# A change to a kernel

A Trainium2 kernel in Tile for eight cores. Each change is traced through the code before it is run; then its result is given, and at the end why.

## The inputs

From the reference program:

~~~python
kernel_name = 'mk_hybrid_d1_jaxref_r8_64d692'
~~~

The reference program's inputs, by name, type and shape, before any split over the cores:

~~~text
L0_attn_a_x: bfloat16 [16, 256, 128]
L0_attn_a_wq: bfloat16 [128, 128]
L0_attn_a_bq: bfloat16 [128]
L0_attn_a_wk: bfloat16 [128, 128]
L0_attn_a_bk: bfloat16 [128]
L0_attn_a_wv: bfloat16 [128, 128]
L0_attn_a_bv: bfloat16 [128]
L0_attn_a_wo: bfloat16 [128, 128]
L0_attn_a_bo: bfloat16 [128]
L0_attn_b_W_qkv: bfloat16 [128, 384]
L0_attn_b_b_qkv: bfloat16 [384]
L0_attn_b_W_proj: bfloat16 [128, 128]
L0_attn_b_b_proj: bfloat16 [128]
L0_ffn_Wr: bfloat16 [128, 8]
L0_ffn_Wg: bfloat16 [8, 128, 512]
L0_ffn_Wu: bfloat16 [8, 128, 512]
L0_ffn_Wd: bfloat16 [8, 512, 128]
~~~

## The kernel

This version passes the check below. Parts that the changes do not touch are left out, as marked.

~~~python
import math
import numpy as np
import ml_dtypes
from contextlib import ExitStack
from concourse import mybir
import concourse.bass as bass
import concourse.tile as tile
F32 = mybir.dt.float32
BF = mybir.dt.bfloat16
ALU = mybir.AluOpType
ACTF = mybir.ActivationFunctionType
AX = mybir.AxisListType
ALL = ("core_a", "core_b", "hbm")
DEPTH_SCALE = 1.0 / math.sqrt(12)
SAFE = 60.0
# ... lines 16 to 20 left out
def kernel(tc, ins, outs):
# ... lines 22 to 24 left out
    V, S, T, G = nc.vector, nc.scalar, nc.tensor, nc.gpsimd
    st = ExitStack()
    with st:
        cst = st.enter_context(tc.tile_pool(name="cst", bufs=1))
        wk = st.enter_context(tc.tile_pool(name="wk", bufs=2))
        ps = st.enter_context(tc.tile_pool(name="ps", bufs=1, space=bass.MemoryType.PSUM))
        def psum(shape, dt, tag, name):
            return ps.tile(shape, dt, tag=tag, bufs={"s": 4, "po": 1, "m": 2, "y": 1}[tag], name=name)
        def after(a, b):
            tc.add_manual_dep(a.ins, b.ins.name,
                              mybir.DependencyInfo(mybir.DependencyClass.NoSync, mybir.DependencyReason.DATA),
                              reason="order")
        x_nat = cst.tile([128, 4, 128], BF, name="x_nat")
        wA = cst.tile([128, 4, 128], BF, name="wA")
        bqk = cst.tile([128, 6], BF, name="bqk")
        bbc = cst.tile([128, 4, 128], BF, name="bbc")
        kk = np.arange(128)
        tri = (kk[:, None] <= kk[None, :]).astype(np.float32)
        mr = np.stack([kk // 8 % 4 == r for r in range(4)] + [kk // 32 == g for g in range(4)], axis=1)
        c_bf = np.concatenate([
            np.eye(128), mr, kk[:, None] // 8 == kk[None, :] // 8, tri, tri, np.ones((128, 128)),
            np.tile(np.arange(1, 129)[None, :], (128, 1)), (tri - 1.0) * 30000.0, (tri - 1.0) * 30000.0,
        ], axis=1).astype(ml_dtypes.bfloat16)
        c_bd = nc.inline_tensor(c_bf, name="c_bf")
        cb = cst.tile([128, 1032], BF, name="cb")
        ident = cb[:, 0:128]
        triU = cb[:, 264:392]
        tri2 = cb[:, 264:520]
        onesm = cb[:, 520:648]
        iota = cb[:, 648:776]
        neg2 = cb[:, 776:1032]
        def xload(b):
            nc.sync.dma_start(x_nat[:, 2 * b:2 * b + 2, :], x_in[b, :, :].rearrange("(t p) c -> p t c", p=128))
        def bload(i, ap):
            nc.sync.dma_start(bbc[:, i, :], ap.rearrange("(o c) -> o c", o=1).to_broadcast([128, 128]))
# ... lines 60 to 72 stand in the diff
        nc.sync.dma_start(wA[:, 3, :], ins["L0_attn_a_wo"][:, :])
        x_prm = cst.tile([128, 2, 256], BF, name="x_prm")
        nc.sync.dma_start(x_prm[:], x_in[:, :, :].rearrange("b (p u) c -> p b (u c)", u=2))
        bload(1, ins["L0_attn_a_bo"][:])
        cload(4, ins["L0_attn_a_bo"][:])
        wg = cst.tile([128, 8, 512], BF, name="wg")
        wu = cst.tile([128, 8, 512], BF, name="wu")
        wd = cst.tile([128, 8, 4, 128], BF, name="wd")
        for e in range(8):
            nc.sync.dma_start(wg[:, e, :], ins["L0_ffn_Wg"][e, :, :])
            nc.sync.dma_start(wu[:, e, :], ins["L0_ffn_Wu"][e, :, :])
            nc.sync.dma_start(wd[:, e, :, :], ins["L0_ffn_Wd"][e, :, :].rearrange("(p j) c -> p j c", j=4))
        wB = cst.tile([128, 384], BF, name="wB")
        nc.sync.dma_start(wB[:], ins["L0_attn_b_W_qkv"][:, :])
        wp = cst.tile([128, 128], BF, name="wp")
        nc.sync.dma_start(wp[:], ins["L0_attn_b_W_proj"][:, :])
        bqkvb = ins["L0_attn_b_b_qkv"]
        nc.sync.dma_start(bqk[:, 2:4], bqkvb[0:256].rearrange("(i c) -> c i", c=128))
# ... lines 91 to 98 stand in the diff
        mhalf = cst.tile([128, 4], F32, name="mhalf")
        PTs = [cst.tile([128, 16, 512], BF, name="PT%d" % b) for b in range(2)]
        qgz = cst.tile([128, 4, 256], BF, name="qgz")
        G.memset(qgz[:], 0.0)
        pzs = []
        for i in range(9):
            pz = psum([128, 512], F32, "s", "pz")
            T.matmul(pz[:], dumi[:, 0:128], dumi[:], start=True, stop=True)
        onesf = cst.tile([1, 128], F32, name="onesf")
        onesc = cst.tile([128, 1], F32, name="onesc")
        vaug = cst.tile([128, 4, 16, 9], BF, name="vaug")
        okf = cst.tile([128, 16], F32, name="okf")
        okt = okf[:, 8:16]
        resb = cst.tile([128, 2, 256], F32, name="resb")
        res = cst.tile([128, 2, 256], F32, name="res")
        cf = cst.tile([128, 264], F32, name="cf")
        mskf = cf[:, 128:132]
        mskg = cf[:, 132:136]
        identf = cf[:, 0:128]
        blkf = cf[:, 136:264]
        bqs = cst.tile([128, 1], F32, name="bqs")
        def early_consts():
            V.memset(mhalf[:], -0.5)
            V.memset(PTs[0][:, :, 0:128], 0.0)
            V.memset(onesf[:], 1.0)
            V.memset(onesc[:], 1.0)
            V.memset(vaug[:, :, :, 8:9], 1.0)
            V.memset(okf[:], 1.0)
        def mid_consts():
            V.tensor_copy(cf[:], cb[:, 0:264])
            V.tensor_scalar(bqs[:], bqk[:, 0:1], 1.0 / math.sqrt(8.0), None, ALU.mult)
        bqb = cst.tile([128, 1], F32, name="bqb")
# ... lines 131 to 136 stand in the diff
                pc = psum([128, 8], F32, "m", "pc")
                T.matmul(pc[:], onesm, wr[:], start=True, stop=True)
                V.scalar_tensor_tensor(wrc[:], pc[:], -1.0 / 128.0, wr[:], ALU.mult, ALU.add)
            pt = psum([128, 128], BF, "m", "ptw")
# ... lines 141 to 200 stand in the diff
            T.matmul(pq[:, 0, :], Wq, xT[:], start=True, stop=True)
# ... lines 202 to 217 stand in the diff
                    rows = slice(32 * g, 32 * g + 32)
                    S.activation(qg[rows, g, :], pq[rows, 0, :], ACTF.Identity, bias=bqf[rows], scale=qs)
            else:
# ... lines 221 to 256 stand in the diff
            V.tensor_copy(fs[:, 1:2], pb[:, 0:1])
            V.tensor_scalar(okf[:, 4 + b:5 + b], pb[:, 1:2], SAFE * SAFE, fs[:, 1:2], ALU.mult, ALU.is_ge)
            yield
        def xlog(b, kind):
# ... lines 261 to 267 stand in the diff
            px = psum([128, 3, 8], F32, "m", "pxl")
            for u in range(2):
                lh = xT[:].rearrange("c (p u) -> c u p", u=2)[:, u, :] if kind == "a" else xT[:, u * 128:(u + 1) * 128]
                T.matmul(px[:, u, :], lh, wr[:], start=True, stop=True)
            T.matmul(px[:, 2, :], bqk[:, i:i + 1].to_broadcast([128, 128]), wrc[:], start=True, stop=True)
# ... lines 273 to 406 stand in the diff
                    T.matmul(pg[:, e:e + 1], GG[:, t, e, :], cw[:, t, e:e + 1], start=(t == 0), stop=(t == 1))
            V.tensor_scalar(gt[:], pg[:], 0.5 * DEPTH_SCALE, None, ALU.mult)
            yield
            for hf in range(2):
                es = slice(4 * hf, 4 * hf + 4)
                pS = psum([128, 4, 2, 128], BF, "m", "pS")
                for e in range(4):
                    for t in range(2):
                        T.transpose(pS[:, e, t, :], GG[:, t, 4 * hf + e, :], ident)
                S.copy(ST[:, es, :], pS[:].rearrange("p e t c -> p e (t c)"))
                yield
            mx = wk.tile([128, 4], F32, tag="mxp", name="mxp")
            V.tensor_reduce(mx[:, 0:1], pm[:], AX.XY, ALU.max)
            V.tensor_reduce(mx[:, 1:3].unsqueeze(2), sel[:], AX.X, ALU.add)
            V.tensor_tensor(mx[:, 3:4], mx[:, 1:2], mx[:, 2:3], ALU.max)
            k = (2 if fi == 0 else 6) + b
# ... lines 423 to 524 stand in the diff
            ng = [sl.tile([128, 128], BF, name="ng%d" % i) for i in range(2)]
            V.tensor_scalar(ng[0][:], triU, 1.0, -NEG, ALU.subtract, ALU.mult)
            V.tensor_tensor(ng[1][:], triU, ident, ALU.subtract)
            V.tensor_scalar(ng[1][:], ng[1][:], 1.0, -NEG, ALU.subtract, ALU.mult)
            nm = [sl.tile([128, 2, 128], BF, name="nm%d" % i) for i in range(2)]
            for i in range(2):
                V.memset(nm[i][:], 0.0)
            big8 = sl.tile([128, 4, 8], F32, name="big8")
            V.memset(big8[:], 3.0e38)
            def ln(bt):
                n = len(bt)
                st6 = sl.tile([128, n, 6], F32, name="s_st6")
                mv = sl.tile([128, n, 2], F32, name="s_mv")
                for i, t in enumerate(bt):
                    V.bn_stats(st6[:, i, :], rv[:, t, :])
                for i, t in enumerate(bt):
                    V.bn_aggr(mv[:, i, :], st6[:, i, :])
                ve = sl.tile([128, n], F32, name="s_ve")
                V.tensor_scalar_add(ve[:], mv[:, :, 1], 1e-5)
                rs = sl.tile([128, n], F32, name="s_rs")
                G.tensor_tensor(rs[:], ve[:], mhalf[:, 0:n], ALU.pow)
                xn = sl.tile([128, n, 128], BF, name="s_xn")
                for i, t in enumerate(bt):
                    V.tensor_scalar(xn[:, i, :], rv[:, t, :], mv[:, i, 0:1], rs[:, i:i + 1], ALU.subtract, ALU.mult)
                pt = psum([128, n, 128], BF, "m", "s_pt")
                for i in range(n):
                    T.transpose(pt[:, i, :], xn[:, i, :], ident)
                xT = sl.tile([128, n * 128], BF, name="s_xT")
                V.tensor_copy(xT[:], pt[:].rearrange("p n c -> p (n c)"))
                return xT
            def attn(b, kind):
                bt = [2 * b, 2 * b + 1]
                xT = ln(bt)
                if kind == "a":
                    Wq, Wk, Wv, Wout = (wA[:, i, :] for i in range(4))
                    i0 = 0
                else:
                    Wq, Wk, Wv, Wout = wB[:, 0:128], wB[:, 128:256], wB[:, 256:384], wp[:]
                    i0 = 2
                bq, bk = bqk[:, i0:i0 + 1], bqk[:, i0 + 1:i0 + 2]
                bv, bo = bbc[:, i0, :], bbc[:, i0 + 1, :]
                pq = psum([128, 2, 256], F32, "m", "s_pq")
                T.matmul(pq[:, 0, :], Wq, xT[:], start=True, stop=True)
                T.matmul(pq[:, 1, :], Wk, xT[:], start=True, stop=True)
                kf = sl.tile([128, 256], BF, name="s_kf")
                V.tensor_scalar(kf[:], pq[:, 1, :], bk, None, ALU.add)
                k4 = sl.tile([128, 4, 256], BF, name="s_k4")
                for r in range(4):
                    V.tensor_scalar(k4[:, r, :], kf[:], mskf[:, r:r + 1], None, ALU.mult)
                qT = sl.tile([128, 256], BF, name="s_qT")
                q32 = sl.tile([128, 256], F32, name="s_q32")
                V.tensor_scalar(q32[:], pq[:, 0, :], bq, None, ALU.add)
                if kind == "a":
                    V.tensor_scalar(qT[:], q32[:], 1.0 / math.sqrt(8.0), None, ALU.mult)
                else:
                    sq = sl.tile([128, 256], F32, name="s_sq")
                    fr = sl.tile([128, 2], F32, name="s_fr")
                    V.tensor_tensor_reduce(sq[:], q32[:], q32[:], 1.0, 0.0, ALU.mult, ALU.add, fr[:, 0:1])
                    V.tensor_reduce(fr[:, 1:2], xT[:], AX.X, ALU.add, apply_absolute_value=True)
                    pf = psum([128, 512], F32, "m", "s_pf")
                    T.matmul(pf[:, 0:1], blkf, fr[:, 0:1], start=True, stop=True)
                    T.matmul(pf[0:1, 128:256], fr[:, 1:2], identf, start=True, stop=True)
                    im = sl.tile([1, 2], F32, name="s_im")
                    V.reduce_max(im[:, 0:1], pf[0:1, 128:256], axis=AX.X)
                    V.tensor_scalar(im[:, 1:2], im[:, 0:1], im[:, 0:1], 0.25, ALU.mult, ALU.mult)
                    T.matmul(pf[:, 256:257], onesf[:], im[:, 1:2], start=True, stop=True)
                    fs = sl.tile([128, 3], F32, name="s_fs")
                    V.tensor_copy(fs[:, 0:1], pf[:, 0:1])
                    V.tensor_scalar(fs[:, 1:2], pf[:, 256:257], fs[:, 0:1], None, ALU.mult)
                    G.tensor_tensor(fs[:, 2:3], fs[:, 1:2], mhalf[:, 0:1], ALU.pow)
                    V.tensor_scalar(qT[:], q32[:], fs[:, 2:3], None, ALU.mult)
                pv = psum([128, 2, 128], F32, "m", "s_pv")
                for i in range(2):
                    T.matmul(pv[:, i, :], xT[:, i * 128:(i + 1) * 128], Wv, start=True, stop=True)
# ... lines 599 to 601 left out
                for h in range(16):
                    g, r = h // 4, h % 4
                    rows = slice(32 * g, 32 * g + 32)
                    p1 = psum([128, 2, 2, 128], F32, "s", "s_p1")
# ... lines 606 to 623 left out
                PT = PTs[b]
                for h in range(16):
                    g, r = h // 4, h % 4
                    rows = slice(32 * g, 32 * g + 32)
                    p2 = psum([128, 2, 2, 128], F32, "s", "s_p2")
                    hs = ident[:, h:h + 1].to_broadcast([128, 128])
                    for kt in range(2):
                        for qt in range(2):
                            qs = slice(qt * 128, (qt + 1) * 128)
# ... lines 633 to 639 left out
                po = psum([128, 2, 16, 9], F32, "po", "s_po")
# ... lines 641 to 652 left out
                aT = sl.tile([128, 2, 128], BF, name="s_aT")
                V.tensor_copy(aT[:], pa[:])
                pr = psum([128, 2, 128], F32, "m", "s_pr")
# ... lines 656 to 659 left out
            def ffn(dst):
                bt = [0, 1, 2, 3]
                xT = ln(bt)
                pl = psum([128, 4, 8], F32, "m", "s_pl")
                for t in bt:
                    T.matmul(pl[:, t, :], xT[:, t * 128:(t + 1) * 128], wr[:], start=True, stop=True)
                lg = sl.tile([128, 4, 8], F32, name="s_lg")
                V.tensor_copy(lg[:], pl[:])
                t8 = sl.tile([128, 4, 8], F32, name="s_t8")
# ... lines 669 to 674 left out
                sel = sl.tile([128, 4, 8], F32, name="s_sel")
                V.tensor_tensor(sel[:], lr[:], lg[:], ALU.not_equal)
                ld = sl.tile([128, 4, 8], F32, name="s_ld")
                V.tensor_tensor(ld[:], lg[:], t8[:, :, 0:1].to_broadcast([128, 4, 8]), ALU.subtract)
                ex = sl.tile([128, 4, 8], F32, name="s_ex")
                S.activation(ex[:], ld[:], ACTF.Exp)
                V.tensor_tensor(ex[:], ex[:], sel[:], ALU.mult)
                sm = sl.tile([128, 8], F32, name="s_sm")
# ... lines 683 to 686 left out
                py = psum([128, 4, 128], F32, "y", "s_py")
                for e in range(8):
# ... lines 689 to 693 left out
                    for j in range(4):
                        pg = psum([128, 512], F32, "s", "s_pg")
# ... lines 696 to 719 left out
        with tc.If(okr < OKMIN, preferred_fallthrough_block=False):
            with tc.tile_pool(name="sl", bufs=1) as sl:
                slow_path(sl)
        every = cst.tile([128, 8, 512], BF, name="every")
        with tc.collective(replica_groups=[list(range(8))], shared_outs=[every[:]], sems=1) as cc:
            (recv,) = cc.sems
            cc.remote_dma_broadcast_einops(every[:], mine[:].rearrange("p b c -> p (b c)"), remote_sem=recv, repeat="R p f -> S p R f")
# ... lines 727 to 729 left out
~~~

## The check

Each version is built for the chip and then run in the instruction-level simulator with its race detector on. The run must end, and the outputs must be finite and agree with the reference within bounds. A version can fail by a data race, a semaphore race, a deadlock, NaN or inf, wrong values, a read of memory that it has not written, or a refusal by the build. The simulator fills memory that was never written with NaN and refuses most reads of bytes that still belong to an earlier tile. Tile gives a tile its slot at its first write; tiles of one tag take their slots in the order in which the code first writes them, while other ready work may be reordered; a deadlock over slots is found when the kernel is built.

## Change 1, to the kernel above

~~~diff
--- before.py
+++ after.py
@@ -60,13 +60,13 @@
         def cload(i, ap):
             nc.sync.dma_start(bqk[:, i:i + 1], ap.rearrange("(c o) -> c o", o=1))
         xload(0)
+        xload(1)
         nc.scalar.dma_start(cb[:], c_bd[:, :])
         nc.sync.dma_start(wA[:, 1, :], ins["L0_attn_a_wk"][:, :])
         nc.scalar.dma_start(wA[:, 0, :], ins["L0_attn_a_wq"][:, :])
         cload(0, ins["L0_attn_a_bq"][:])
         nc.scalar.dma_start(wA[:, 2, :], ins["L0_attn_a_wv"][:, :])
         cload(1, ins["L0_attn_a_bk"][:])
-        xload(1)
         bload(0, ins["L0_attn_a_bv"][:])
         wr = cst.tile([128, 8], BF, name="wr")
         nc.sync.dma_start(wr[:], ins["L0_ffn_Wr"][:, :])
@@ -91,8 +91,9 @@
         bload(2, bqkvb[256:384])
         bload(3, ins["L0_attn_b_b_proj"][:])
         cload(5, ins["L0_attn_b_b_proj"][:])
+        man = tc.manual_schedule(engines={mybir.EngineType.PE, mybir.EngineType.Activation, mybir.EngineType.DVE})
+        man.__enter__()
         dumi = cst.tile([128, 512], BF, name="dumi")
-        DVE = mybir.EngineType.DVE
         V.memset(dumi[:], 0.0)
         dumo = cst.tile([128, 2], F32, name="dumo")
         S.activation(dumo[:, 0:1], dumi[:, 0:1], ACTF.Exp)
@@ -131,6 +132,26 @@
         ww = cst.tile([128, 2, 8], BF, name="ww")
         wrc = cst.tile([128, 8], BF, name="wrc")
         xls = [cst.tile([128, 2, 8], F32, name="xls%d" % b) for b in range(2)]
+        C = [dict(), dict()]
+        def stats(src):
+            st6 = wk.tile([128, 2, 6], F32, tag="st6", bufs=4, name="st6")
+            mv = wk.tile([128, 2, 2], F32, tag="mv", bufs=4, name="mv")
+            for i in range(2):
+                V.bn_stats(st6[:, i, :], src[:, i, :])
+            for i in range(2):
+                V.bn_aggr(mv[:, i, :], st6[:, i, :])
+            ve = wk.tile([128, 2], F32, tag="ve", bufs=4, name="ve")
+            V.tensor_scalar_add(ve[:], mv[:, :, 1], 1e-5)
+            rs = wk.tile([128, 2], F32, tag="rs", bufs=4, name="rs")
+            G.tensor_tensor(rs[:], ve[:], mhalf[:, 0:2], ALU.pow)
+            return mv, ve, rs
+        def normalize(src, mv, rs):
+            xn = wk.tile([128, 2, 128], BF, tag="xn", name="xn")
+            for i in range(2):
+                V.tensor_scalar(xn[:, i, :], src[:, i, :], mv[:, i, 0:1], rs[:, i:i + 1], ALU.subtract, ALU.mult)
+            return xn
+        def rview(b):
+            return res[:, b, :].rearrange("p (u c) -> p u c", u=2)
         def router_weights(kind):
             i, Wout = (0, wA[:, 3, :]) if kind == "a" else (1, wp[:])
             if kind == "a":
@@ -141,60 +162,36 @@
             T.transpose(pt[:], Wout, ident)
             wt = wk.tile([128, 128], BF, tag="wt", name="wt")
             V.tensor_copy(wt[:], pt[:])
+            yield
             pw = psum([128, 8], F32, "m", "pww")
             T.matmul(pw[:], wt[:], wrc[:], start=True, stop=True)
             V.tensor_copy(ww[:, i, :], pw[:])
             yield
-        def stats(src, anchor=None):
-            st6 = wk.tile([128, 2, 6], F32, tag="st6", bufs=4, name="st6")
-            mv = wk.tile([128, 2, 2], F32, tag="mv", bufs=4, name="mv")
-            for i in range(2):
-                bs = V.bn_stats(st6[:, i, :], src[:, i, :])
-                if anchor is not None:
-                    after(bs, anchor)
-                V.bn_aggr(mv[:, i, :], st6[:, i, :])
-            ve = wk.tile([128, 2], F32, tag="ve", bufs=4, name="ve")
-            V.tensor_scalar_add(ve[:], mv[:, :, 1], 1e-5)
-            rs = wk.tile([128, 2], F32, tag="rs", bufs=4, name="rs")
-            G.tensor_tensor(rs[:], ve[:], mhalf[:, 0:2], ALU.pow)
-            return mv, ve, rs
-        def layernorm(src, anchor=None, mid=None):
-            mv, ve, rs = stats(src, anchor)
-            if mid is not None:
-                mid()
-            xn = wk.tile([128, 2, 128], BF, tag="xn", name="xn")
-            for i in range(2):
-                V.tensor_scalar(xn[:, i, :], src[:, i, :], mv[:, i, 0:1], rs[:, i:i + 1], ALU.subtract, ALU.mult)
+        def addb(b, kind):
+            src = x_prm if kind == "a" else res
+            i = 1 if kind == "a" else 3
+            G.tensor_tensor(resb[:, b, :].rearrange("p (u c) -> p u c", u=2), src[:, b, :].rearrange("p (u c) -> p u c", u=2),
+                            bbc[:, i, :].unsqueeze(1).to_broadcast([128, 2, 128]), ALU.add)
+        def w_of(kind):
+            if kind == "a":
+                return [wA[:, i, :] for i in range(4)] + [bqk[:, 0:1], bqk[:, 1:2], bbc[:, 0, :]]
+            return [wB[:, 0:128], wB[:, 128:256], wB[:, 256:384], wp[:], bqk[:, 2:3], bqk[:, 3:4], bbc[:, 2, :]]
+        def prep(b, kind):
+            c = C[b]
+            src = x_nat[:, 2 * b:2 * b + 2, :] if kind == "a" else rview(b)
+            Wq, Wk, Wv, Wout, bq, bk, bv = w_of(kind)
+            c["Wout"] = Wout
+            mv, ve, rs = stats(src)
+            c["ve"], c["rs"] = ve, rs
+            yield
+            xn = normalize(src, mv, rs)
+            yield
             pt = psum([128, 2, 128], BF, "m", "pt")
             for i in range(2):
                 T.transpose(pt[:, i, :], xn[:, i, :], ident)
             xT = wk.tile([128, 256], BF, tag="xT", name="xT")
             V.tensor_copy(xT[:], pt[:].rearrange("p n c -> p (n c)"))
-            return xT, ve, rs
-        C = [dict(), dict()]
-        def addb(b, kind):
-            src = x_prm if kind == "a" else res
-            i = 1 if kind == "a" else 3
-            G.tensor_tensor(resb[:, b, :].rearrange("p (u c) -> p u c", u=2), src[:, b, :].rearrange("p (u c) -> p u c", u=2),
-                            bbc[:, i, :].unsqueeze(1).to_broadcast([128, 2, 128]), ALU.add)
-            yield
-        def prep(b, kind):
-            c = C[b]
-            if kind == "a":
-                if b == 0:
-                    xT, ve, rs = layernorm(x_nat[:, 0:2, :], mid=mid_consts)
-                else:
-                    xT, ve, rs = layernorm(x_nat[:, 2:4, :], anchor=c["anchor"])
-                Wq, Wk, Wv, Wout = (wA[:, i, :] for i in range(4))
-                bq, bk = bqk[:, 0:1], bqk[:, 1:2]
-                bv = bbc[:, 0, :]
-            else:
-                xT, ve, rs = layernorm(res[:, b, :].rearrange("p (u c) -> p u c", u=2))
-                Wq, Wk, Wv, Wout = wB[:, 0:128], wB[:, 128:256], wB[:, 256:384], wp[:]
-                bq, bk = bqk[:, 2:3], bqk[:, 3:4]
-                bv = bbc[:, 2, :]
-            c["Wout"], c["xT"], c["Wv"], c["bv"] = Wout, xT, Wv, bv
-            c["ve"], c["rs"] = ve, rs
+            c["xT"] = xT
             yield
             pq = psum([128, 2, 256], F32, "m", "pq")
             T.matmul(pq[:, 1, :], Wk, xT[:], start=True, stop=True)
@@ -202,16 +199,19 @@
             qk = wk.tile([128, 2, 256], BF, tag="qk", name="qk")
             k4 = wk.tile([128, 4, 256], BF, tag="k4", name="k4")
             c["qk"], c["k4"] = qk, k4
-            V.tensor_scalar(qk[:, 1, :], pq[:, 1, :], bk, None, ALU.add)
             if kind == "a":
-                bqf, qs = bqs, 1.0 / math.sqrt(8.0)
+                bqf, qs, ms = bqs, 1.0 / math.sqrt(8.0), mskf
             else:
                 bqf, qs = bqb, 1.0
                 if b == 0:
                     V.tensor_copy(bqb[:], bq)
                 fr = wk.tile([128, 3], F32, tag="fr", name="fr")
+                fs = wk.tile([128, 8], F32, tag="fs", name="fs")
                 sq = wk.tile([128, 256], BF, tag="sq", name="sq")
+                im = wk.tile([1, 2], F32, tag="im", name="im")
+                V.tensor_reduce(fr[:, 2:3], xT[:], AX.X, ALU.add, apply_absolute_value=True)
                 S.activation(sq[:], pq[:, 0, :], ACTF.Square, bias=bqb[:], accum_out=fr[:, 0:1])
+            V.tensor_scalar(qk[:, 1, :], pq[:, 1, :], bk, None, ALU.add)
             if b == 0:
                 qg = qgz
                 for g in range(4):
@@ -221,36 +221,53 @@
                 qg = wk.tile([128, 4, 256], BF, tag="qg", bufs=1, name="qg")
                 V.tensor_scalar(qk[:, 0, :], pq[:, 0, :], bq, qs, ALU.add, ALU.mult)
             c["qg"] = qg
-            ms = mskf
+            yield
             if kind == "b":
-                V.tensor_reduce(fr[:, 2:3], xT[:], AX.X, ALU.add, apply_absolute_value=True)
                 pf = psum([128, 512], F32, "m", "pf")
-                T.matmul(pf[:, 0:1], blkf, fr[:, 0:1], start=True, stop=True)
                 T.matmul(pf[0:1, 128:256], fr[:, 2:3], identf, start=True, stop=True)
-                im = wk.tile([1, 2], F32, tag="im", name="im")
                 V.reduce_max(im[:, 0:1], pf[0:1, 128:256], axis=AX.X)
                 V.tensor_scalar(im[:, 1:2], im[:, 0:1], im[:, 0:1], 0.25, ALU.mult, ALU.mult)
+                yield
+                T.matmul(pf[:, 0:1], blkf, fr[:, 0:1], start=True, stop=True)
                 T.matmul(pf[:, 256:257], onesf[:], im[:, 1:2], start=True, stop=True)
-                fs = wk.tile([128, 8], F32, tag="fs", name="fs")
                 V.tensor_copy(fs[:, 0:1], pf[:, 0:1])
                 V.tensor_scalar(fs[:, 2:3], pf[:, 256:257], fs[:, 0:1], None, ALU.mult)
                 G.tensor_tensor(fs[:, 3:4], fs[:, 2:3], mhalf[:, 0:1], ALU.pow)
-                V.tensor_scalar(fs[:, 4:8], mskf, fs[:, 3:4], None, ALU.mult)
                 ms = fs[:, 4:8]
-                c["fr"], c["i4"] = fr, (im, pf, fs)
+                c["fr"], c["im"], c["fs"] = fr, im, fs
+                yield
+            pv = psum([128, 2, 128], F32, "m", "pv")
+            for i in range(2):
+                T.matmul(pv[:, i, :], xT[:, i * 128:(i + 1) * 128], Wv, start=True, stop=True)
+            if kind == "b":
+                V.tensor_scalar(ms, mskf, fs[:, 3:4], None, ALU.mult)
+            V.tensor_scalar(k4[:, 0, :], qk[:, 1, :], ms[:, 0:1], None, ALU.mult)
             if b == 1:
                 for g in range(4):
                     V.tensor_scalar(qg[:, g, :], qk[:, 0, :], mskg[:, g:g + 1], None, ALU.mult)
-            yield
-            for r in range(4):
-                c["k4i"] = V.tensor_scalar(k4[:, r, :], qk[:, 1, :], ms[:, r:r + 1], None, ALU.mult)
+            for r in range(1, 4):
+                V.tensor_scalar(k4[:, r, :], qk[:, 1, :], ms[:, r:r + 1], None, ALU.mult)
+            V.tensor_tensor(vaug[:, 2 * b:2 * b + 2, :, 0:8], pv[:].rearrange("p t (h d) -> p t h d", d=8),
+                            bv.rearrange("p (h d) -> p h d", d=8).unsqueeze(1).to_broadcast([128, 2, 16, 8]), ALU.add)
+            yield
+        def bound_a(b):
+            mq = wk.tile([128, 3], F32, tag="mq", name="mq")
+            qk = C[b]["qk"]
+            qs = C[b]["qg"][:].rearrange("p g c -> p (g c)") if b == 0 else qk[:, 0, :]
+            V.tensor_reduce(mq[:, 0:1], qs, AX.X, ALU.max, apply_absolute_value=True)
+            V.tensor_reduce(mq[:, 1:2], qk[:, 1, :], AX.X, ALU.max, apply_absolute_value=True)
+            V.tensor_tensor(mq[:, 2:3], mq[:, 0:1], mq[:, 1:2], ALU.mult)
+            yield
+            pm = psum([128, 1], F32, "m", "pmx")
+            T.matmul(pm[:], blkf, mq[:, 2:3], start=True, stop=True)
+            V.tensor_scalar(okf[:, b:b + 1], pm[:], SAFE, None, ALU.is_le)
             yield
         def bound_b(b):
             c = C[b]
-            qk, fr = c["qk"], c["fr"]
-            im, pf, fs = c["i4"]
+            qk, fr, im, fs = c["qk"], c["fr"], c["im"], c["fs"]
             sq = wk.tile([128, 256], BF, tag="sq", name="sq2")
             V.tensor_tensor_reduce(sq[:], qk[:, 1, :], qk[:, 1, :], 1.0, 0.0, ALU.mult, ALU.add, fr[:, 1:2])
+            yield
             pb = psum([128, 2], F32, "m", "pb")
             T.matmul(pb[:, 0:1], blkf, fr[:, 1:2], start=True, stop=True)
             T.matmul(pb[:, 1:2], onesf[:], im[:, 1:2], start=True, stop=True)
@@ -261,7 +278,8 @@
             c = C[b]
             xT, ve, rs = c["xT"], c["ve"], c["rs"]
             if kind == "a":
-                _, ve, rs = stats(x_prm[:, b, :].rearrange("p (u c) -> p u c", u=2), c["k4i"])
+                _, ve, rs = stats(x_prm[:, b, :].rearrange("p (u c) -> p u c", u=2))
+                yield
             i = 4 if kind == "a" else 5
             sd = wk.tile([128, 2], F32, tag="sd", name="sd")
             V.tensor_tensor(sd[:], ve[:], rs[:], ALU.mult)
@@ -273,134 +291,119 @@
             V.tensor_tensor(xls[b][:], px[:, 0:2, :], sd[:].unsqueeze(2).to_broadcast([128, 2, 8]), ALU.mult)
             V.tensor_tensor(xls[b][:], xls[b][:], px[:, 2:3, :].to_broadcast([128, 2, 8]), ALU.add)
             yield
-        def vproj(b, kind):
-            c = C[b]
-            xT, Wv, bv = c["xT"], c["Wv"], c["bv"]
-            pv = psum([128, 2, 128], F32, "m", "pv")
-            for i in range(2):
-                T.matmul(pv[:, i, :], xT[:, i * 128:(i + 1) * 128], Wv, start=True, stop=True)
-            V.tensor_tensor(vaug[:, 2 * b:2 * b + 2, :, 0:8], pv[:].rearrange("p t (h d) -> p t h d", d=8),
-                            bv.rearrange("p (h d) -> p h d", d=8).unsqueeze(1).to_broadcast([128, 2, 16, 8]), ALU.add)
-            yield
-        def scores(b, kind):
-            c = C[b]
-            k4, qg, PT = c["k4"], c["qg"], PTs[b]
-            c["exps"] = []
-            for r in range(4):
-                for g in range(4):
-                    h = 4 * g + r
-                    p2 = psum([128, 512], F32, "s", "p2")
-                    o = 128 if kind == "a" else 0
-                    pem = kind == "a" and b == 1
-                    if pem:
-                        T.matmul(p2[:, 128:384], ident, neg2, start=True, stop=False, skip_group_check=True)
-                    T.matmul(p2[:, o:256], k4[:, r, 128:256], qg[:, g, o:256], start=not pem, stop=True, skip_group_check=pem)
-                    T.matmul(p2[:, 256:512], k4[:, r, 0:128], qg[:, g, :], start=not pem, stop=True, skip_group_check=pem)
-                    c["exps"].append(S.activation(PT[:, h, o:512], p2[:, o:512], ACTF.Exp))
-                if kind == "a" and b == 0:
-                    eng = V
-                    d = PT[:].rearrange("p (g r) c -> p g r c", r=4)[:, :, r, 128:384]
-                    eng.tensor_tensor(d, d, tri2.unsqueeze(1).to_broadcast([128, 4, 256]), ALU.mult)
+        def attention(kind):
+            p2s = {}
+            o = 128 if kind == "a" else 0
+            def score(i):
+                c, h = C[i // 16], i % 16
+                g, r = h % 4, h // 4
+                k4, qg = c["k4"], c["qg"]
+                p2 = psum([128, 512], F32, "s", "p2")
+                p2s[i] = p2
+                pem = kind == "a"
+                if pem:
+                    T.matmul(p2[:, 128:384], ident, neg2, start=True, stop=False, skip_group_check=True)
+                T.matmul(p2[:, o:256], k4[:, r, 128:256], qg[:, g, o:256], start=not pem, stop=True, skip_group_check=pem)
+                T.matmul(p2[:, 256:512], k4[:, r, 0:128], qg[:, g, :], start=not pem, stop=True, skip_group_check=pem)
+            def pv(i):
+                b, h = i // 16, i % 16
+                h = 4 * (h % 4) + h // 4
+                c, PT = C[b], PTs[b]
+                if i % 16 == 0:
+                    c["po"] = psum([128, 2, 16, 9], F32, "po" if b == 0 else "y", "po")
+                for u in range(2):
+                    for kt in range(2):
+                        blk = PT[:, h, 256 * (1 - kt):256 * (2 - kt)]
+                        if kind == "a":
+                            lh = blk.rearrange("p (c w) -> p c w", w=2)[:, :, u]
+                        else:
+                            lh = blk[:, u * 128:(u + 1) * 128]
+                        T.matmul(c["po"][:, u, h, :], lh, vaug[:, 2 * b + kt, h, :], start=(kt == 0), stop=(kt == 1))
+            for i in range(3):
+                score(i)
+            for i in range(32):
+                h = 4 * (i % 4) + (i % 16) // 4
+                S.activation(PTs[i // 16][:, h, o:512], p2s.pop(i)[:, o:512], ACTF.Exp)
+                if i + 3 < 32:
+                    score(i + 3)
+                if i >= 1:
+                    pv(i - 1)
                 yield
-        def pv(b, kind):
-            c, PT = C[b], PTs[b]
-            po = psum([128, 2, 16, 9], F32, "po", "po")
-            c["po"] = po
-            for r in range(4):
-                for g in range(4):
-                    h = 4 * g + r
-                    for u in range(2):
-                        for kt in range(2):
-                            blk = PT[:, h, 256 * (1 - kt):256 * (2 - kt)]
-                            if kind == "a":
-                                lh = blk.rearrange("p (c w) -> p c w", w=2)[:, :, u]
-                            else:
-                                lh = blk[:, u * 128:(u + 1) * 128]
-                            T.matmul(po[:, u, h, :], lh, vaug[:, 2 * b + kt, h, :], start=(kt == 0), stop=(kt == 1))
-                yield
-        def fin(b, kind):
+            pv(31)
+            yield
+        def fin_route(b, fi):
             c = C[b]
             po = c["po"]
+            src = rview(b)
             rd = wk.tile([128, 2, 16], F32, tag="rd", name="rd")
             V.reciprocal(rd[:], po[:, :, :, 8])
             on = wk.tile([128, 2, 16, 8], BF, tag="on", name="on")
             V.tensor_tensor(on[:], po[:, :, :, 0:8], rd[:].unsqueeze(3).to_broadcast([128, 2, 16, 8]), ALU.mult)
-            i = 0 if kind == "a" else 1
+            yield
             pa = psum([128, 2, 128], BF, "m", "pa")
             for u in range(2):
                 T.transpose(pa[:, u, :], on[:, u].rearrange("p h d -> p (h d)"), ident)
             aT = wk.tile([128, 2, 128], BF, tag="aT", name="aT")
             V.tensor_copy(aT[:], pa[:])
+            yield
             pr = psum([128, 272], F32, "m", "pr")
             for u in range(2):
-                T.matmul(pr[:, 256 + 8 * u:264 + 8 * u], aT[:, u, :], ww[:, i, :], start=True, stop=True)
+                T.matmul(pr[:, 256 + 8 * u:264 + 8 * u], aT[:, u, :], ww[:, fi, :], start=True, stop=True)
             for u in range(2):
                 T.matmul(pr[:, u * 128:(u + 1) * 128], aT[:, u, :], c["Wout"], start=True, stop=True)
             lg = wk.tile([128, 2, 8], F32, tag="lg", name="lg")
-            c["lg"] = lg
             V.tensor_tensor(lg[:], xls[b][:], pr[:, 256:272].rearrange("p (u e) -> p u e", u=2), ALU.add)
-            V.tensor_tensor(res[:, b, :], resb[:, b, :], pr[:, 0:256], ALU.add)
-            yield
-        def bound_a(b):
-            qk = C[b]["qk"]
-            mq = wk.tile([128, 3], F32, tag="mq", name="mq")
-            qs = C[b]["qg"][:].rearrange("p g c -> p (g c)") if b == 0 else qk[:, 0, :]
-            i0 = V.tensor_reduce(mq[:, 0:1], qs, AX.X, ALU.max, apply_absolute_value=True)
-            i1 = V.tensor_reduce(mq[:, 1:2], qk[:, 1, :], AX.X, ALU.max, apply_absolute_value=True)
-            for i in (i0, i1):
-                after(i, C[1]["k4i"])
-            V.tensor_tensor(mq[:, 2:3], mq[:, 0:1], mq[:, 1:2], ALU.mult)
-            pm = psum([128, 1], F32, "m", "pmx")
-            T.matmul(pm[:], blkf, mq[:, 2:3], start=True, stop=True)
-            V.tensor_scalar(okf[:, b:b + 1], pm[:], SAFE, None, ALU.is_le)
-            yield
-        def route(b, fi):
-            c = C[b]
-            src = res[:, b, :].rearrange("p (u c) -> p u c", u=2)
-            pl = c["lg"]
             t8 = wk.tile([128, 2, 8], F32, tag="t8", name="t8")
             for t in range(2):
-                V.max(t8[:, t, :], pl[:, t, :])
+                V.max(t8[:, t, :], lg[:, t, :])
             sel = wk.tile([128, 2, 8], BF, tag="sel", name="sel")
-            V.tensor_tensor(sel[:], pl[:], t8[:, :, 1:2].to_broadcast([128, 2, 8]), ALU.is_ge)
+            V.tensor_tensor(sel[:], lg[:], t8[:, :, 1:2].to_broadcast([128, 2, 8]), ALU.is_ge)
+            V.tensor_tensor(res[:, b, :], resb[:, b, :], pr[:, 0:256], ALU.add)
+            yield
+            mv, ve, rs = stats(src)
             pp = psum([128, 2, 8], F32, "m", "pp")
             T.matmul(pp[:, 0, :], triU, sel[:, 0, :], start=True, stop=True)
             T.matmul(pp[:, 1, :], onesm, sel[:, 0, :], start=True, stop=False)
             T.matmul(pp[:, 1, :], triU, sel[:, 1, :], start=False, stop=True)
-            mv, ve, rs = stats(src)
-            yield
-            xn = wk.tile([128, 2, 128], BF, tag="xn", name="xn")
-            for i in range(2):
-                V.tensor_scalar(xn[:, i, :], src[:, i, :], mv[:, i, 0:1], rs[:, i:i + 1], ALU.subtract, ALU.mult)
-            pm = wk.tile([128, 2, 8], F32, tag="pm", name="pm")
+            pm = wk.tile([128, 2, 8], BF, tag="pm", name="pm")
             V.tensor_tensor(pm[:], pp[:], sel[:], ALU.mult)
-            sm = wk.tile([128, 2, 1], F32, tag="sm", name="sm")
-            V.tensor_tensor(sm[:], t8[:, :, 0:1], t8[:, :, 1:2], ALU.add)
-            ld = wk.tile([128, 2, 8], F32, tag="ld", name="ld")
-            V.scalar_tensor_tensor(ld[:], pl[:], 2.0, sm[:].to_broadcast([128, 2, 8]), ALU.mult, ALU.subtract)
-            yield
             GG = wk.tile([128, 2, 8, 128], BF, tag="GG", name="GG")
             xg = wk.tile([128, 8, 128], BF, tag="xg", name="xg")
             ST = wk.tile([128, 8, 256], BF, tag="ST", name="ST")
             gt = wk.tile([128, 8], F32, tag="gt", name="gt")
             c["rt"] = (xg, ST, gt)
-            for es in (slice(0, 2), slice(2, 4), slice(4, 8)):
-                n = es.stop - es.start
-                for e in range(es.start, es.stop):
-                    for t in range(2):
-                        V.tensor_scalar(GG[:, t, e, :], iota, pm[:, t, e:e + 1], None, ALU.is_equal)
-                px = psum([128, n, 128], F32, "m", "px")
+            def onehot(e0, e1):
+                n = e1 - e0
+                V.tensor_tensor(GG[:, :, e0:e1, :], iota.unsqueeze(1).unsqueeze(1).to_broadcast([128, 2, n, 128]),
+                                pm[:, :, e0:e1].unsqueeze(3).to_broadcast([128, 2, n, 128]), ALU.is_equal)
+            def gather(e0, e1):
+                px = psum([128, e1 - e0, 128], F32, "m", "px")
                 for t in range(2):
-                    T.matmul(px[:], xn[:, t, :], GG[:, t, es, :], start=(t == 0), stop=(t == 1))
-                S.copy(xg[:, es, :], px[:])
-                yield
-            th = wk.tile([128, 2, 8], F32, tag="th", name="th")
+                    T.matmul(px[:], xn[:, t, :], GG[:, t, e0:e1, :], start=(t == 0), stop=(t == 1))
+                S.copy(xg[:, e0:e1, :], px[:])
+            onehot(0, 2)
+            yield
+            xn = normalize(src, mv, rs)
+            onehot(2, 4)
+            yield
+            gather(0, 2)
+            yield
+            gather(2, 4)
+            onehot(4, 8)
+            sm = wk.tile([128, 2, 1], F32, tag="sm", name="sm")
+            V.tensor_tensor(sm[:], t8[:, :, 0:1], t8[:, :, 1:2], ALU.add)
+            ld = wk.tile([128, 2, 8], F32, tag="ld", name="ld")
+            V.scalar_tensor_tensor(ld[:], lg[:], 2.0, sm[:].to_broadcast([128, 2, 8]), ALU.mult, ALU.subtract)
             hr = wk.tile([128, 2], F32, tag="hr", name="hr")
             V.tensor_scalar(hr[:], rs[:], 0.5, None, ALU.mult)
+            yield
+            gather(4, 8)
+            th = wk.tile([128, 2, 8], F32, tag="th", name="th")
             for t in range(2):
                 S.activation(th[:, t, :], ld[:, t, :], ACTF.Tanh, scale=hr[:, t:t + 1])
             cw = wk.tile([128, 2, 8], BF, tag="cw", name="cw")
             V.scalar_tensor_tensor(cw[:], th[:], 1.0, sel[:], ALU.add, ALU.mult)
+            yield
             pg = psum([128, 8], F32, "m", "pgt")
             for e in range(8):
                 for t in range(2):
@@ -423,102 +426,119 @@
             V.tensor_scalar(okf[:, k:k + 1], mx[:, 0:1], float(CAP), None, ALU.is_le)
             V.tensor_scalar(okt[:, k - 2:k - 1], mx[:, 3:4], 2.0, None, ALU.is_le)
             yield
-        def experts(b, dst):
-            c = C[b]
-            xg, ST, gt = c["rt"]
-            py = psum([128, 2, 128], F32, "y", "py")
-            pe = psum([128, 4, 128], F32, "po", "pe")
-            c["silus"] = []
-            hhs = {}
-            def up(e):
+        def experts(dst):
+            sgs, hhs, pus, ybs, pys = {}, {}, {}, {}, {}
+            def up(i):
+                b, e = i // 8, i % 8
+                xg = C[b]["rt"][0]
                 pg = psum([128, 4, 128], F32, "s", "pg")
-                pu = psum([128, 4, 128], F32, "s", "pu")
+                pus[i] = psum([128, 4, 128], F32, "s", "pu")
                 for j in range(4):
                     T.matmul(pg[:, j, :], wg[:, e, j::4], xg[:, e, :], start=True, stop=True)
                 for j in range(4):
-                    T.matmul(pu[:, j, :], wu[:, e, j::4], xg[:, e, :], start=True, stop=True)
-                sg = wk.tile([128, 4, 128], BF, tag="sg", bufs=3, name="sg")
-                c["silus"].append(S.activation(sg[:], pg[:], ACTF.Silu))
-                hhs[e] = wk.tile([128, 4, 128], BF, tag="hh", bufs=4, name="hh")
-                V.tensor_tensor(hhs[e][:], sg[:], pu[:], ALU.mult)
-            def down(e):
+                    T.matmul(pus[i][:, j, :], wu[:, e, j::4], xg[:, e, :], start=True, stop=True)
+                sgs[i] = wk.tile([128, 4, 128], BF, tag="sg", bufs=3, name="sg")
+                S.activation(sgs[i][:], pg[:], ACTF.Silu)
+            def mul(i):
+                hhs[i] = wk.tile([128, 4, 128], BF, tag="hh", bufs=4, name="hh")
+                V.tensor_tensor(hhs[i][:], sgs.pop(i)[:], pus.pop(i)[:], ALU.mult)
+            def down(i):
+                b, e = i // 8, i % 8
+                gt = C[b]["rt"][2]
+                pe = psum([128, 128], F32, "s" if i >= 14 else ("po" if e % 2 == 0 else "m"), "pe")
+                hh = hhs.pop(i)
                 for j in range(4):
-                    T.matmul(pe[:, e % 4, :], hhs[e][:, j, :], wd[:, e, j, :], start=(j == 0), stop=(j == 3))
-                yb = wk.tile([128, 128], BF, tag="yb", bufs=4, name="yb")
-                S.activation(yb[:], pe[:, e % 4, :], ACTF.Copy, scale=gt[:, e:e + 1])
+                    T.matmul(pe[:], hh[:, j, :], wd[:, e, j, :], start=(j == 0), stop=(j == 3))
+                ybs[i] = wk.tile([128, 128], BF, tag="yb", bufs=5, name="yb")
+                S.activation(ybs[i][:], pe[:], ACTF.Copy, scale=gt[:, e:e + 1])
+            def scat(i):
+                b, e = i // 8, i % 8
+                ST = C[b]["rt"][1]
+                if e == 0:
+                    pys[b] = psum([128, 2, 128], F32, "y", "py")
+                yb = ybs.pop(i)
                 for u in range(2):
-                    T.matmul(py[:, u, :], ST[:, e, u * 128:(u + 1) * 128], yb[:], start=(e == 0 and u == 0), stop=(e == 7), skip_group_check=True)
-            up(0)
-            yield
-            for e in range(1, 8):
-                up(e)
+                    T.matmul(pys[b][:, u, :], ST[:, e, u * 128:(u + 1) * 128], yb[:], start=(e == 0 and u == 0), stop=(e == 7), skip_group_check=True)
+                if e == 7:
+                    V.tensor_tensor(dst[:, b, :], res[:, b, :], pys[b][:].rearrange("p u c -> p (u c)"), ALU.add)
+            for i in range(20):
+                if i < 16:
+                    up(i)
+                if 0 <= i - 1 < 16:
+                    mul(i - 1)
+                if 0 <= i - 2 < 16:
+                    down(i - 2)
+                if i < 16:
+                    if i >= 4:
+                        scat(i - 4)
+                elif i == 16:
+                    scat(12)
+                    scat(13)
+                elif i < 19:
+                    scat(i - 3)
                 yield
-                down(e - 1)
-                yield
-            down(7)
-            yield
-            V.tensor_tensor(dst[:, b, :], res[:, b, :], py[:].rearrange("p u c -> p (u c)"), ALU.add)
-            yield
         def run(*gens):
             for g in gens:
                 for _ in g:
                     pass
-        def chain(*gens):
-            for g in gens:
-                yield from g
-        def step(*gens):
-            for g in gens:
-                next(g, None)
+        def drive(main, plan, slots):
+            for i in range(slots):
+                for g, n in plan.get(i, ()):
+                    for _ in range(n):
+                        next(g, None)
+                next(main, None)
         mine = cst.tile([128, 2, 256], BF, name="mine")
-        pre = None
+        early_consts()
+        p0, p1 = prep(0, "a"), prep(1, "a")
+        next(p0)
+        mid_consts()
+        next(p1)
+        next(p0)
+        next(p0)
+        next(p1)
+        G.memset(PTs[1][:, :, 0:128], 0.0)
+        run(p0)
         for fi, kind in enumerate("ab"):
-            sc0, sc1 = scores(0, kind), scores(1, kind)
-            p0, p1 = pv(0, kind), pv(1, kind)
+            att = attention(kind)
+            addb(0, kind)
+            rw, xl0, xl1 = router_weights(kind), xlog(0, kind), xlog(1, kind)
+            bnd = bound_a if kind == "a" else bound_b
+            b0, b1 = bnd(0), bnd(1)
             if kind == "a":
-                with tc.manual_schedule(engines={DVE}):
-                    early_consts()
-                    run(prep(0, kind))
-                C[1]["anchor"] = C[0]["k4i"]
-                G.memset(PTs[1][:, :, 0:128], 0.0)
-                side = chain(vproj(0, kind), prep(1, kind), vproj(1, kind), router_weights(kind), addb(0, kind), xlog(0, kind),
-                             addb(1, kind), xlog(1, kind), bound_a(0))
+                plan = {2: [(p1, 1)], 4: [(p1, 1)], 6: [(p1, 1)], 8: [(rw, 1)], 10: [(rw, 1), (xl0, 1)], 12: [(xl1, 1), (xl0, 1)], 14: [(b0, 1), (xl1, 1)]}
             else:
-                side = chain(xlog(0, kind), prep(1, kind), vproj(1, kind), addb(1, kind), xlog(1, kind), bound_b(0))
-            step(sc0, side, side, side, sc0, side, p0, side, sc0, side, p0, side, sc0, p0, side)
-            run(side)
-            step(p0, p0)
-            r0 = chain(fin(0, kind), route(0, fi))
-            step(r0, r0, sc1, p1, r0, sc1, p1, r0, r0, sc1, p1, r0, sc1)
-            if pre is not None:
-                after(C[0]["exps"][0], pre)
-            after(C[1]["exps"][0], C[0]["exps"][-1])
-            dummy = S.activation(dumo[:, 1:2], dumi[:, 0:1], ACTF.Silu)
-            after(dummy, C[1]["exps"][-1])
+                p1 = prep(1, "b")
+                plan = {0: [(p1, 1)], 3: [(p1, 1)], 4: [(p1, 1)], 5: [(p1, 1)], 6: [(p1, 1)], 7: [(p1, 1)], 8: [(p1, 1), (rw, 1)], 9: [(p1, 1), (rw, 1)],
+                        11: [(xl0, 1)], 13: [(xl1, 1)], 15: [(b0, 1)]}
+            drive(att, plan, 17)
+            addb(1, kind)
+            run(xl0)
+            r0 = fin_route(0, fi)
+            plan = {0: [(r0, 1)], 2: [(r0, 1), (b0, 1)], 4: [(r0, 1)], 6: [(r0, 1)], 8: [(r0, 1)], 10: [(r0, 1)], 11: [(xl1, 1)], 12: [(r0, 1)], 13: [(b1, 1)], 15: [(b1, 1)]}
+            drive(att, plan, 16)
+            run(att, xl1)
+            S.activation(dumo[:, 1:2], dumi[:, 0:1], ACTF.Silu)
             dst = res if fi == 0 else mine
-            run(p1, r0)
-            x0 = experts(0, dst)
-            r1 = chain(fin(1, kind), route(1, fi))
+            r1 = fin_route(1, fi)
+            ex = experts(dst)
+            next(r0)
+            next(r1)
             if kind == "a":
-                r1 = chain(r1, bound_a(1))
+                p0 = prep(0, "b")
             else:
-                r1 = chain(r1, bound_b(1))
-            for _ in range(18):
-                step(r1, x0)
-            run(r1, x0)
-            after(C[0]["silus"][0], dummy)
-            x1 = experts(1, dst)
-            if kind == "a":
-                side = chain(prep(0, "b"), vproj(0, "b"), addb(0, "b"), router_weights("b"))
-            else:
-                side = iter(())
-            step(x1)
-            for _ in range(17):
-                step(x1, side)
-            run(x1, side)
-            after(C[1]["silus"][0], C[0]["silus"][-1])
-            if kind == "a":
-                pre = S.activation(dumo[:, 0:1], dumi[:, 0:1], ACTF.Exp)
-                after(pre, C[1]["silus"][-1])
+                p0 = iter(())
+            plan = {1: [(r0, 1), (r1, 1)], 2: [(r0, 1), (r1, 1)], 3: [(r0, 1), (r1, 1)], 4: [(r0, 1), (r1, 1)], 5: [(r0, 1), (r1, 1)], 6: [(r1, 1)], 7: [(r1, 1)],
+                    8: [(r1, 1)], 9: [(r1, 1)], 10: [(r1, 1)], 11: [(r1, 1)],
+                    13: [(p0, 1)], 14: [(p0, 1)], 15: [(p0, 1)], 16: [(p0, 1)], 17: [(p0, 1)], 18: [(p0, 1)], 19: [(p0, 1)]}
+            for i in range(20):
+                for g, n in plan.get(i, ()):
+                    for _ in range(n):
+                        next(g, None)
+                next(ex, None)
+                if i == 15 and kind == "a":
+                    S.activation(dumo[:, 0:1], dumi[:, 0:1], ACTF.Exp)
+            run(r0, r1, ex, p0)
+        man.__exit__(None, None, None)
         def slow_path(sl):
             rv = res[:].rearrange("p b (u c) -> p (b u) c", u=2)
             V.tensor_copy(rv, x_prm[:].rearrange("p b (u c) -> p (b u) c", u=2))
~~~

### Trace

1. The hunks in order.
 - Loads: `xload(1)` moves ahead of the `cb` load.
 - `tc.manual_schedule` is entered for PE, Activation and DVE before `dumi`; the name `DVE` goes.
 - Helpers: `stats` and `normalize` are split; `rview` and `w_of` are added.
 - `router_weights` gains a yield.
 - `prep` becomes staged (tag "m": `pt`, `pq`, `pf`, `pv`) and absorbs the V projection into `vaug`.
 - `bound_a`, `bound_b` and `xlog` gain yields.
 - `attention` replaces `scores` and `pv` (tag "s" 4 slots; `po` on tag "po" for b=0, "y" for b=1); b=0 is now masked by `neg2`.
 - `fin_route` merges `fin` and `route`; `pm` becomes BF and the one-hots become one `tensor_tensor`.
 - `experts` runs 16 items over both batches; `pe` takes "po", "m" or "s"; `yb` has 5 buffers.
 - New driver plans; `after` edges are dropped.

2. PSUM total. "s" 4, "po" 1, "m" 2, "y" 1 make 8 banks of 2 KiB, unchanged. `po` is 2*16*9*4 = 1152 bytes and `px` for four experts is 2048 bytes; each fits one bank. SBUF growth is one `yb` buffer of 256 bytes, while `pm` shrinks.

3. With three engines held to program order, can a slot wait form a cycle? It cannot if the emission order is itself a legal serial order, with never more live tiles of a tag than slots. Each tag is traced below.

4. Tag "s" in `attention`. `score(0..2)` fill three slots. Trip 0: exp 0 reads slot 0, `score(3)` takes the fourth. Trip 1: exp 1, then `score(4)` needs the slot of tile 0, whose exp came a trip earlier. Trip 16: exp 16, `score(19)`, `pv(15)`. Trip 28 issues `score(31)`; later trips issue none. `pv(31)` follows the loop. Every reader precedes the reusing write.

5. Is `k4` of batch 1 there for `score(16)`? That is trip 13. For "a", `prep` yields after stats, normalize, xT, qg and vaug: five steps. `p1` does two before the loop and one each at slots 2, 4, 6. For "b" there are seven steps, at slots 0, 3, 4, 5, 6, 7, 8; slot 9 finds it finished. `c["k4"]` is set and written by slot 8. Closed by the plan.

6. Tag "po" and "y". `drive(att, plan, 17)` runs trips 0 to 16, so `pv(15)` is issued before `r0`'s first step reads `po[:, :, :, 8]` in slot 0 of the second drive. `pv(16)` first writes "y" in trip 17. The two drives make 33 nexts, equal to 32 trip yields plus the final one, so `pv(31)` is issued before `next(r1)` reads it. `scat(0)` first writes `py` at i=4, after that read.

7. Tag "m". Nearly every tile is written and read inside one step. The exception is `pf`, held over a yield. In attention "b" it spans slots 6 to 7, where only the scores and pv run between. In experts "a", `p0` steps at 13 to 19: `pf` is born at 17 and finished at 18; between them `down(15)` takes "s" because of `i >= 14`. The last "m" `pe` is `down(13)` at i=15. Never more than two are live.

8. Experts, by hand. i=0: `up(0)` takes two "s". i=1: `up(1)` takes two more, `mul(0)` frees `pu` 0. i=2: `up(2)` needs `pg` 0 (Silu issued) and `pu` 0 (freed), `mul(1)`, `down(0)`. i=4: `scat(0)`. i=11: `scat(7)` adds into `dst` and frees "y"; `scat(8)` at i=12 takes it. i=16: `mul(15)`, `down(14)`, `scat(12)`, `scat(13)`. i=17: `down(15)`, `scat(14)`. i=18: `scat(15)`. All sixteen go through once. Live `yb` stays at or below 3 of 5, `hh` at most 2 of 4, `sg` 2 of 3.

9. Are routing results written before they are read? `fin_route` steps: 1 on, 2 aT, 3 res, 4 to 5 one-hots, 6 to 8 gathers, 9 gt, 10 and 11 ST, 12 checks. `r0` has seven steps in the second drive and the eighth before experts, so all `xg` for b=0 exists at `up(0)`. gt comes at slot 1 (needed by `down(0)`, i=2); ST at 2 and 3 (needed at 4). `r1` does step k+1 at slot k: gather(4,8) at 7 before `up(8)`; gt at 8 before `down(8)` at 10; ST at 9 and 10 before `scat(8)` at 12. Closed.

10. Second layer's input. `prep(0,"b")` first runs at slot 13, after `scat(7)` wrote `res[:, 0, :]` at 11. `prep(1,"b")` starts in the next loop pass, after `scat(15)`. The generators fetch `C[b]` lazily, but `c["Wout"]` is replaced only at 13, after `r0` used it. `qgz` is rewritten at slot 16, after the last score and `bound_a(0)`.

11. Masking of b=0. `neg2` starts columns 128:384, clearing the bank's bits and setting those columns. The next two matmuls have no start: 128:256 and 256:384 accumulate, 384:512 finds clear bits and overwrites. The Trainium skill's PSUM page states exactly this add-or-overwrite rule. Additive -30000 where `tri` is 0 makes exp 0, equal to the old product with `tri2`. Columns 0:128 of both `PTs` are zeroed by `early_consts` and `G.memset`.

12. Head mapping. `score` takes g = h%4, r = h//4; the exp writes head 4*(i%4)+(i%16)//4 = 4g+r; `pv` uses the same formula with `vaug`. Consistent. Each `po` group is start then stop back to back, so another group's clear in that bank does no harm. `py` starts only at e=0, u=0, and PE order is kept.

13. `pm` in BF. Counts reach at most 256, integers exact in bf16, so the comparison with `iota` and the CAP test keep their value. The new one-hot operands have free dims [2, n, 128]: three, within the three-pattern form the Trainium skill's page on DVE scalar operands names. The engine is DVE, all in SBUF.

14. `xlog` needs `wrc`: for "a", `router_weights` runs at slots 8 and 10, and `xl0` uses `wrc` at 12. `ww` is done at 10 ("a") or 9 ("b"), before `fin_route` step 3. `xls` is filled by 12 and 14, or 11 and 13. `xlog("b")` uses `ve`, `rs` from `prep`; the four-deep tags give sequence 7 and 8 there, and fin's 9 and 10 replace 5 and 6. Correct values survive.

15. Bounds. `b0` has its second step at slot 2 of the second drive, `b1` at 13 and 15; all `okf` columns the old code wrote are still written. In `bound_b`, `im`, `fr`, `fs` are wk tiles with two buffers, one per batch. `ms = fs[:, 4:8]` is written in the step with `pv`, before `k4` reads it; `fs[:, 3:4]` comes from the `pow` one step earlier. `bqb` is copied in `prep(0,"b")` and reused by b=1.

16. Dropped `after` edges concerned only order; Tile's data tracking still supplies waits. The removed names `DVE`, `chain` and `step` have no use in the printed remainder; the omitted lines cannot be checked.

17. Weighing. The riskiest access is `pf` kept over a yield beside two "m" slots; the "s" choice at `i >= 14` closes it. The second is reuse of "y" for `po`, closed by `next(r1)` before `scat(0)`. No fault was found in the printed lines, so the forecast is a pass, with the remaining doubt on the manual schedule of three engines.

Verdict before the run: it passes the check (chance of passing: 83 in 100).

### Result

The version passed the check.

## Why change 1 passed

A near version deadlocked:

~~~text
concourse.bass_interp.DeadlockException: Deadlock detected!
Tile pe_1263 (needed by I-1264, InstMatmult from kernel.py::452) is waiting for a slot of tag 'm' of pool 'ps' (bufs=2); all of that tag's slots are held by pf_1259, pq_1234.
If the tiles on a line above must be live at the same time, raise bufs= for their tag or give some of them another tag.
Core 0, ins I-1265, InstMatmult from kernel.py::452 deadlocked waiting for instruction I-1264, InstMatmult from kernel.py::452 to start in instruction I-1265
Core 0, ins I-1266, InstMatmult from kernel.py::452 deadlocked waiting for instruction I-1265, InstMatmult from kernel.py::452 to start in instruction I-1266
[cut]
~~~

From that version to this one (the hunks that bear on the fault; 3 others are left out):

~~~diff
--- before.py
+++ after.py
@@ -228,6 +220,15 @@
             else:
                 qg = wk.tile([128, 4, 256], BF, tag="qg", bufs=1, name="qg")
+                V.tensor_scalar(qk[:, 0, :], pq[:, 0, :], bq, qs, ALU.add, ALU.mult)
             c["qg"] = qg
+            yield
             if kind == "b":
+                pf = psum([128, 512], F32, "m", "pf")
+                T.matmul(pf[0:1, 128:256], fr[:, 2:3], identf, start=True, stop=True)
+                V.reduce_max(im[:, 0:1], pf[0:1, 128:256], axis=AX.X)
+                V.tensor_scalar(im[:, 1:2], im[:, 0:1], im[:, 0:1], 0.25, ALU.mult, ALU.mult)
+                yield
+                T.matmul(pf[:, 0:1], blkf, fr[:, 0:1], start=True, stop=True)
+                T.matmul(pf[:, 256:257], onesf[:], im[:, 1:2], start=True, stop=True)
                 V.tensor_copy(fs[:, 0:1], pf[:, 0:1])
                 V.tensor_scalar(fs[:, 2:3], pf[:, 256:257], fs[:, 0:1], None, ALU.mult)
~~~

The weakest place is tag 'm' (`"m": 2`) while experts and `prep(0, "b")` interleave under `tc.manual_schedule`, which keeps PE, Activation and DVE in program order. In the near version pq still had reads to come when pf was taken: the context lines of the hunk show `V.tensor_copy(fs[:, 0:1], pf[:, 0:1])` right after the `qg` block, with pf born before that block. By the printed plan pq falls at slot 16 and pf at slot 17; then `down(15)` at i=17 asks for an 'm' slot. That is likely pe_1263; the message names the holders as "pf_1259, pq_1234".

Neither holder can be freed. The remaining pf matmuls come later on PE, behind the blocked one. The `qg` activations that read `pq[rows, 0, :]` come later on Activation, behind the `yb` activation that reads pe. The rule is in the message: both slots of the tag are held.

Two things in the passing version break this. All pq reads now stand before the `yield` that follows `c["qg"] = qg`, so only pf lives across a yield, and `"s" if i >= 14` takes `down(15)` off 'm'. Only the first is in the printed hunk; that the near version lacked the second is inferred from the 'm' in the message. By count each alone would suffice here: pf with pe is two of two, or pq with pf is two of two. Neither was run alone. The 's' slots are free by then, since `up` stops after i=15.

On a chip. No chip run of this version is shown, and a pass in the simulator leaves that open.

The trace in hindsight. The forecast was right. Step 7 decided it: pq is read within one step, pf lives from slot 17 to 18, and `down(15)` takes 's'. Step 17 says of pf "the "s" choice at `i >= 14` closes it"; that choice is enough but not needed in this version: pf plus an 'm' pe would be two tiles in two slots, because pq's reads were already issued at slot 16. The moved pq reads protect as well. The trace never named pq and pf live together as the danger.

The pass settles the doubt about the manual schedule for the simulator. Step 16 left the names in omitted lines open; the build and run close that. Step 9 is false where it puts the one-hots at steps 4 to 5 only: `onehot(4, 8)` runs in step 7, still before `gather(4, 8)` in step 8. The other counts hold on recount.

To carry over. When generators are interleaved under a manual schedule, list at each yield the PSUM tiles of a tag that still have reads or writes to come, and compare that number plus the next requester with the tag's slots.
